# A change to a kernel

A Trainium2 kernel in raw Bass. Each change is traced through the code before it is run; then its result is given, and at the end why.

## The inputs

From the reference program:

~~~python
kernel_name = 'mk_cond_resid_d4_seqx_r4_f21a11'
~~~

The reference program's inputs, by name, type and shape:

~~~text
x: float32 [128, 64, 512]
itok_B_0_7: int32 [128]
fside_8xS_0: float32 [8, 64]
itok_B_0_3: int32 [128]
itok_B_1_198: int32 [128]
itok_B_0_6: int32 [128]
L0_cond_weights: float32 [8, 64, 64]
L1_cond_W_base: float32 [512, 512]
L1_cond_Wt: float32 [512, 512]
L1_cond_A: float32 [4, 16, 512]
L1_cond_B_w: float32 [4, 512, 16]
L1_cond_Wp: float32 [512, 512]
L1_cond_scaling: float32 [4]
L2_cond_weights: float32 [200, 64, 64]
L3_cond_W: float32 [512, 512]
L3_cond_A: float32 [8, 16, 512]
L3_cond_Bm: float32 [8, 512, 16]
L3_cond_scalings: float32 [8]
~~~

## The kernel

This version passes the check below. Parts that the changes do not touch are left out, as marked.

~~~python
from contextlib import ExitStack
import concourse.bass as bass
import numpy as np
from concourse import mybir
from concourse.alu_op_type import AluOpType as ALU
B, C, T = 128, 64, 512
NS, NC = 8, 200
E1, E3, RK = 4, 8, 16
COMBOS = E1 * E3
KT = T // 128
RB = 2 * RK
R1_ROWS, Q3_ROWS = COMBOS * RK, E3 * RK
PAIRS = B // 2
GP = 4
# ... lines 15 to 19 left out
def need(engine, semaphore, value):
    if not isinstance(value, int) or value > 0:
# ... lines 22 to 30 left out
def before_end(h, ahead, end=GROUPS):
    return not isinstance(h, int) or h + ahead < end
def group_use(h, parity):
    return (h + 2 - parity) // 2
def build(nc, x, subjects, conditions, adapters, bias, w0t, w2, wbase, w3t, wt, wpt, a1t, bwt, a3t, bmt,
          scale1, scale3, out):
    r_table = nc.dram_tensor("r_table", [2 * (R1_ROWS + Q3_ROWS), T], f32).ap()
    w2_batch = nc.dram_tensor("w2_batch", [B, C * C], f32).ap()
    ctx = ExitStack()
    with ctx:
        def sb(name, shape, dt=f32):
            return ctx.enter_context(nc.sbuf_tensor(name, shape, dt))
        def sem(name):
            return ctx.enter_context(nc.semaphore(name))
        bank = [ctx.enter_context(nc.psum_tensor(f"bank{i}", [128, 512], f32)) for i in range(8)]
        yt_ps, z_ps, out_ps, l_ps, beta_ps = bank[0:2], bank[2:4], bank[4:6], bank[6], bank[7]
        wbase_sb = sb("wbase_sb", [128, KT, T])
        n3_sb = sb("n3_sb", [128, KT, T])
        wt_sb = sb("wt_sb", [128, KT, T])
        wpt_sb = sb("wpt_sb", [128, KT, T])
        a1t_sb = sb("a1t_sb", [128, KT, E1 * RK])
        bwt_sb = sb("bwt_sb", [128, KT, E1 * RK])
        a3t_sb = sb("a3t_sb", [128, KT, E3 * RK])
        q3_sb = sb("q3_sb", [128, T])
        scale1_sb = sb("scale1_sb", [128, E1])
        scale3_sb = sb("scale3_sb", [128, 1])
        bias_sb = sb("bias_sb", [NS, 2, C])
        subj_i = sb("subj_i", [NS, B], i32)
        subj_f = sb("subj_f", [NS, B])
        cond_sb = sb("cond_sb", [B, 1], i32)
        row_i = sb("row_i", [128, 1], i32)
        row_f = sb("row_f", [128, 1])
        second = sb("second", [128, 1])
        r_row = sb("r_row", [128, 3])
        r_of_a = sb("r_of_a", [128, PAIRS])
        onehot = sb("onehot", [NS, B])
        adapters_sb = sb("adapters_sb", [128, 2, B], i32)
        combo_sb = sb("combo_sb", [128, B], i32)
        r_rows = sb("r_rows", [128, PAIRS], i32)
        w0_table = sb("w0_table", [128, NS, C])
        ident = sb("ident", [128, 128])
        ones = sb("ones", [128, 128])
        ones_r = sb("ones_r", [128, 128], f32r)
        own_half = sb("own_half", [128, 128])
        own_adapter = sb("own_adapter", [128, E3])
        q_sb = sb("q_sb", [128, KT, 2, E1 * RK])
        qn_sb = sb("qn_sb", [128, T])
        qa_sb = sb("qa_sb", [128, E3, E1 * RK])
        q3_hi = sb("q3_hi", [128, T], f32r)
        q3_lo = sb("q3_lo", [128, T], f32r)
        n13 = sb("n13", [128, KT, 2, T], f32r)
        pg_f = sb("pg_f", [128, KT, (E1 + E3) * RK])
        pg = sb("pg", [128, 2, KT, (E1 + E3) * RK], f32r)
        u_table = sb("u_table", [128, COMBOS, KT, 2, RB], f32r)
        r_f = wpt_sb[:, :, :]
# ... lines 86 to 94 stand in the diff
        bw_hi = [sb(f"bw_hi{i}", [128, GP, 128], f32r) for i in range(2)]
        bw_lo = [sb(f"bw_lo{i}", [128, GP, 128], f32r) for i in range(2)]
        l_sb = [sb(f"l_sb{i}", [128, GP, 128]) for i in range(2)]
        beta_sb = [sb(f"beta_sb{i}", [128, GP, 128]) for i in range(2)]
        r_at = [sb(f"r_at{i}", [128, 1], i32) for i in range(GP)]
        r_sb = [sb(f"r_sb{i}", [128, T], f32r) for i in range(2 * GP)]
        y_f = [sb(f"y_f{i}", [128, KT, 128]) for i in range(2)]
        y_sb = [sb(f"y_sb{i}", [128, KT, 2, 128], f32r) for i in range(2)]
        u_sb = [sb(f"u_sb{i}", [128, KT, 2, 2, RB], f32r) for i in range(2)]
        zx = [sb(f"zx{i}", [128, 256]) for i in range(2)]
        zw = [sb(f"zw{i}", [128, 256]) for i in range(2)]
        zs = [sb(f"zs{i}", [128, 128]) for i in range(2)]
# ... lines 107 to 115 stand in the diff
        w2_gathered, w2_plus_i, w2_stored = sem("w2_gathered"), sem("w2_plus_i"), sem("w2_stored")
        r_loaded = [sem(f"r_loaded{i}") for i in range(2 * GP)]
        out_stored = [sem(f"out_stored{i}") for i in range(GP)]
        table_stored = sem("table_stored")
        own_half_ready = sem("own_half_ready")
        zeroed, const_ready = sem("zeroed"), sem("const_ready")
        r_row_ready, r_rows_ready, r_at_ready = sem("r_row_ready"), sem("r_rows_ready"), sem("r_at_ready")
        w0_table_ready = sem("w0_table_ready")
# ... lines 124 to 129 stand in the diff
        pg_done, pg_f_ready, pg_hi_ready, pg_ready = sem("pg_done"), sem("pg_f_ready"), sem("pg_hi_ready"), sem("pg_ready")
        bc_done = sem("bc_done")
        dve_self, act_self, pool_self = sem("dve_self"), sem("act_self"), sem("pool_self")
        u_table_ready = sem("u_table_ready")
        w0_ready = sem("w0_ready")
        bw_f_ready, bw_hi_ready, bw_ready = sem("bw_f_ready"), sem("bw_hi_ready"), sem("bw_ready")
        ones_ready, ones_r_ready = sem("ones_ready"), sem("ones_r_ready")
        lb_done, lb_evacuated = sem("lb_done"), sem("lb_evacuated")
        yt_done, y_f_ready, y_hi_ready, y_ready = sem("yt_done"), sem("y_f_ready"), sem("y_hi_ready"), sem("y_ready")
        u_ready = sem("u_ready")
        z_done, zx_ready, zw_ready, zs_ready = sem("z_done"), sem("zx_ready"), sem("zw_ready"), sem("zs_ready")
        zm_ready, z_hi_ready, z_ready = sem("zm_ready"), sem("z_hi_ready"), sem("z_ready")
        out_done, out_copied = sem("out_done"), sem("out_copied")
        chunks = "(k p) n -> p k n"
        x_rows = x.rearrange("b c t -> (b c) t").rearrange("(g j p) t -> g p j t", j=GP, p=128)
        out_rows = out.rearrange("b c t -> (b c) t").rearrange("(q p) t -> q p t", p=128)
        block = ctx.enter_context(nc.Block())
        @block.sync
        def _(sp):
            sp.dma_start(wpt_sb[:], wpt.rearrange(chunks, p=128)).then_inc(loaded["wpt"], 16)
            sp.dma_start(bwt_sb[:], bwt.rearrange(chunks, p=128)).then_inc(loaded["bwt"], 16)
            sp.dma_start(n3_sb[:], w3t.rearrange(chunks, p=128)).then_inc(loaded["w3t"], 16)
            sp.dma_start(a3t_sb[:], a3t.rearrange(chunks, p=128)).then_inc(loaded["a3t"], 16)
            sp.dma_start(q3_sb[:], bmt).then_inc(loaded["bmt"], 16)
            sp.dma_start(wbase_sb[:], wbase.rearrange(chunks, p=128)).then_inc(loaded["wbase"], 16)
            sp.dma_start(wt_sb[:], wt.rearrange(chunks, p=128)).then_inc(loaded["wt"], 16)
            sp.dma_start(a1t_sb[:], a1t.rearrange(chunks, p=128)).then_inc(loaded["a1t"], 16)
            def fetch_w2(h, parity):
                for b in range(2):
                    half = slice(64 * b, 64 * b + 64)
                    sp.dma_start(w2_i[parity][half, :, half],
                                 w2_groups[bass.ds(h, 1), b].rearrange("o d j c -> (o d) j c")).then_inc(w2_loaded[parity], 16)
            def fetch_x(h, parity):
                sp.dma_start(x_sb[parity], x_rows[bass.ds(h, 1)].rearrange("o p j t -> (o p) j t")
                             ).then_inc(x_loaded[parity], 16)
            r_part1 = r_table[0:2 * R1_ROWS, :].rearrange("(h c p) n -> h c p n", h=2, p=128)
            q3_part2 = r_table[2 * R1_ROWS:, :].rearrange("(h p) n -> h p n", h=2)
            def store_r_table(hl, ready, r_part, q3_part):
                sp.wait_ge(ready, 5)
# ... lines 169 to 174 stand in the diff
            sp.dma_start(w2_batch[0:first, :], w2_rows[0:first, :]).then_inc(w2_first_stored, 16)
            store_r_table(0, r_hi_ready, r_hi, q3_hi)
            sp.wait_ge(zeroed, 4)
# ... lines 178 to 190 stand in the diff
                    if j == 0 and before_end(h, 1):
                        need(sp, yt_done, GP * h)
                        fetch_x(h + 1, 1 - parity)
                    if j == 1 and before_end(h, 2):
                        need(sp, lb_done, h + 1)
                        fetch_w2(h + 2, parity)
                    if j or not isinstance(h, int) or h > 0:
                        store(GP * h + j - 1, (j - 1) % GP)
            every_group(nc, EN.SP, group)
            store(PAIRS - 1, GP - 1)
            for slot in range(GP):
                sp.wait_ge(out_stored[slot], 16 * GROUPS)
        @block.tensor
        def _(pe):
            def accumulate(dst, lhs, rhs, **flags):
                for k in range(KT):
                    last = nc.tensor.matmul(dst, lhs(k), rhs(k), start=(k == 0), stop=(k == KT - 1), **flags)
                return last
            def cols(m):
                return slice(128 * m, 128 * m + 128)
            pe.wait_ge(loaded["wpt"], 16)
            pe.wait_ge(loaded["bwt"], 16)
            for m in range(KT):
                last = accumulate(bank[6][:, 64 * m:64 * m + 64], lambda k: wpt_sb[:, k, cols(m)], lambda k: bwt_sb[:, k, :])
            last.then_inc(q_done, 1)
# ... lines 216 to 226 stand in the diff
            pe.wait_ge(n1_ready, 1)
            for m in range(KT):
                last = accumulate(bank[4][:, cols(m)], lambda k: wbase_sb[:, k, cols(m)], lambda k: a3t_sb[:, k, :])
            last.then_inc(pg_done, 1)
            pe.wait_ge(loaded["wt"], 16)
            pe.wait_ge(loaded["a1t"], 16)
            for m in range(KT):
# ... lines 234 to 239 stand in the diff
                pe.wait_ge(r_f_ready, m + 1)
                accumulate(bank[m][:, :], lambda k: wbase_sb[:, k, cols(m)], lambda k: n3_sb[:, k, :]).then_inc(n13_done, 1)
            def channel_products(h, parity):
                need(pe, w0_ready, 2 * GP * (h + 1))
                need(pe, w2_loaded[parity], 32 * group_use(h, parity))
                need(pe, lb_evacuated, 2 * h)
                for j in range(GP):
                    nc.tensor.matmul(l_ps[:, cols(j)], w0_i[parity][:, j, :], w2_i[parity][:, j, :], start=True, stop=True)
                need(pe, bw_ready, h + 1)
                nc.tensor.matmul(beta_ps[:, :], ones_r[:, :], bw_hi[parity][:, :, :].rearrange("p j n -> p (j n)"),
                                 start=True, stop=False)
                nc.tensor.matmul(beta_ps[:, :], ones_r[:, :], bw_lo[parity][:, :, :].rearrange("p j n -> p (j n)"),
                                 start=False, stop=True).then_inc(lb_done, 1)
            def y_product(h, parity, j, uses):
                if j == 0:
                    need(pe, x_loaded[parity], 16 * uses)
                    need(pe, lb_evacuated, 2 * (h + 1))
                need(pe, y_f_ready, GP * h + j - 1)
                for k in range(KT):
                    last = nc.tensor.matmul(yt_ps[j % 2][:, cols(k)], x_sb[parity][:, j, cols(k)], l_sb[parity][:, j, :],
                                            start=True, stop=True)
                last.then_inc(yt_done, 1)
            n13_product(0)
            n13_product(1)
            pe.wait_ge(pg_f_ready, 2)
            pe.wait_ge(bias_cols_ready, 2)
            pe.wait_ge(ones_r_ready, 1)
            channel_products(0, 0)
            n13_product(2)
            pe.wait_ge(n13_ready, 2)
            y_product(0, 0, 0, 1)
            y_product(0, 0, 1, 1)
            n13_product(3)
            def group(h, parity):
# ... lines 274 to 279 stand in the diff
                        last = nc.tensor.matmul(z_ps[even][:, 0:256],
                                                u_sb[even][:, k, :, :, :].rearrange("p h b r -> p (h b r)"),
                                                y_sb[even][:, k, :, :].rearrange("p h n -> p (h n)"),
                                                start=(k == 0), stop=(k == KT - 1))
                    last.then_inc(z_done, 1)
                    if isinstance(h, int) and t == 0:
                        pe.wait_ge(n13_ready, KT)
                    need(pe, out_copied, t - 1)
                    for k in range(KT):
                        for yp, np_ in ((0, 0), (0, 1), (1, 0)):
                            nc.tensor.matmul(out_ps[even][:, :], y_sb[even][:, k, yp, :], n13[:, k, np_, :],
                                             start=(k == 0 and yp == 0 and np_ == 0), stop=False)
                    if j == 0 and before_end(h, 1):
                        channel_products(h + 1, 1 - parity)
                    if j < 2:
                        y_product(h, parity, j + 2, 0)
                    elif before_end(h, 1):
                        y_product(h + 1, 1 - parity, j - 2, group_use(h + 1, 1 - parity))
                    need(pe, z_ready, t + 1)
                    need(pe, r_loaded[parity * GP + j], 16 * group_use(h, parity))
                    nc.tensor.matmul(out_ps[even][:, :], z_hi[even][:, :], r_sb[parity * GP + j][:, :], start=False, stop=False)
                    nc.tensor.matmul(out_ps[even][:, :], z_lo[even][:, :], r_sb[parity * GP + j][:, :],
                                     start=False, stop=True).then_inc(out_done, 1)
            every_group(nc, EN.PE, group)
        @block.scalar
        def _(act):
            act.dma_start(scale1_sb[:, :], scale1.to_broadcast([128, E1])).then_inc(loaded["scales"], 16)
# ... lines 307 to 313 stand in the diff
                act.dma_start(w0_table[64 * copy:64 * copy + 64, :, :], w0t.rearrange("s d c -> d s c")
                              ).then_inc(loaded["w0"], 16)
            def pair_w0(h, parity, j):
                for b in range(2):
                    half = slice(64 * b, 64 * b + 64)
                    s = nc.scalar.value_load(subj_i[0:1, bass.ds(2 * (GP * h + j) + b, 1)], min_val=0, max_val=NS - 1)
                    nc.scalar.copy(w0_i[parity][half, j, half],
                                   w0_table[half, bass.ds(s, 1), :].rearrange("p o c -> p (o c)")).then_inc(w0_ready, 1)
            def bw_high(h, parity):
                need(act, bw_f_ready, h + 1)
                nc.scalar.copy(bw_hi[parity][:, :, :], bw_f[:, :, :]).then_inc(bw_hi_ready, 1)
            def n13_high(m):
                act.wait_ge(n13_done, m + 1)
                nc.scalar.copy(n13[:, m, 0, :], bank[m][:, :]).then_inc(n13_hi_ready, 1)
            act.wait_ge(ones_ready, 1)
            nc.scalar.copy(ones_r[:, :], ones[:, :]).then_inc(ones_r_ready, 1)
            act.wait_ge(q3_ready, 1)
            nc.scalar.copy(q3_hi[:, :], q3_sb[:, :]).then_inc(r_hi_ready, 1)
# ... lines 332 to 345 stand in the diff
                for k in range(KT):
                    nc.scalar.copy(
# ... lines 348 to 369 stand in the diff
                    even = j % 2
                    before = not isinstance(h, int) or t > 0
                    need(act, z_done, t + 1)
                    nc.scalar.copy(zx[even][0:64, :], z_ps[even][64:128, 0:256])
                    nc.scalar.copy(zx[even][64:128, :], z_ps[even][0:64, 0:256]).then_inc(zx_ready, 1)
                    if before_end(h, 0, GROUPS - 1) or j < GP - 1:
                        y_hi(t + 1, 1 - even)
                    if before:
                        copy_out(t - 1, 1 - even, (j - 1) % GP, (h if j else h - 1))
                    need(act, zm_ready, t + 1)
                    nc.scalar.copy(z_hi[even][:, :], zm[even][:, :]).then_inc(z_hi_ready, 1)
                    if before_end(h, 2):
                        if j == 0:
                            need(act, lb_done, h + 1)
                        pair_w0(h + 2, parity, j)
                        if j == 2:
                            bw_high(h + 2, parity)
            every_group(nc, EN.Activation, group)
            copy_out(PAIRS - 1, 1, GP - 1, GROUPS - 1)
        @block.vector
# ... lines 390 to 451 stand in the diff
                    nc.vector.tensor_scalar(r_row[rows, 0:1], second[rows, :],
                                            float(2 * R1_ROWS + hl * (Q3_ROWS - R1_ROWS) - RK),
                                            float(hl * R1_ROWS - 64 * hl - RB * b), ALU.mult, ALU.add).then_inc(r_row_ready, 1)
                    nc.vector.memset(own_half[rows, 64 * b:64 * b + 64], 1.0).then_inc(own_half_ready, 1)
                    nc.vector.memset(own_half[rows, 64 * (1 - b):64 * (1 - b) + 64], 0.0).then_inc(own_half_ready, 1)
            nc.vector.tensor_scalar(r_row[:, 1:2], second[:, :], float(RK - E1 * RK), float(E1 * RK), ALU.mult, ALU.add).then_inc(r_row_ready, 1)
            nc.vector.tensor_scalar(r_row[:, 2:3], second[:, :], float(-RK), float(RK), ALU.mult, ALU.add).then_inc(r_row_ready, 1)
# ... lines 459 to 464 stand in the diff
                for b in range(2):
                    rows = slice(64 * hl + RB * b, 64 * hl + RB * b + RB)
                    nc.vector.tensor_scalar(r_of_a[rows, :], a_by_pair[rows, :, b], r_row[rows, 1:2], r_row[rows, 0:1],
                                            ALU.mult, ALU.add).then_inc(r_row_ready, 1)
            dve.wait_ge(r_row_ready, 11)
            for hl in range(2):
                for b in range(2):
# ... lines 472 to 479 stand in the diff
            nc.vector.tensor_copy(pg_f[:, :, 0:E1 * RK], bank[6][:, 0:256].rearrange("p (m r) -> p m r", m=KT)).then_inc(pg_f_ready, 1)
            dve.wait_ge(bc_done, 1)
            by_batch = bank[7][:, 0:B].rearrange("p (q b) -> p q b", b=2)
            for b in range(2):
                nc.vector.tensor_copy(bias_cols[64 * b:64 * b + 64, :], by_batch[64 * b:64 * b + 64, :, b]).then_inc(bias_cols_ready, 1)
            dve.wait_ge(pg_hi_ready, 1)
            dve.wait_ge(pg_f_ready, 2)
            minus_hi(pg[:, 1, :, :], pg_f[:, :, :], pg[:, 0, :, :]).then_inc(pg_ready, 1)
            def n13_low(m):
                dve.wait_ge(n13_hi_ready, m + 1)
                minus_hi(n13[:, m, 1, :], bank[m][:, :], n13[:, m, 0, :]).then_inc(n13_ready, 1)
            def bw_low(h, parity):
# ... lines 492 to 508 stand in the diff
                nc.vector.tensor_copy(beta_sb[parity][:, :, :], beta_ps[:, :].rearrange("p (j n) -> p j n", j=GP)).then_inc(lb_evacuated, 1)
            def y_plus_beta(t, parity, j, h):
                if j == 0:
                    need(dve, lb_evacuated, 2 * (h + 1))
                need(dve, yt_done, t + 1)
                nc.vector.tensor_tensor(
                    y_f[j % 2][:, :, :], yt_ps[j % 2][:, :].rearrange("p (k n) -> p k n", k=KT),
                    beta_sb[parity][:, j:j + 1, :].to_broadcast([128, KT, 128]), ALU.add).then_inc(y_f_ready, 1)
            def y_lo(t, even):
                need(dve, y_hi_ready, t + 1)
                minus_hi(y_sb[even][:, :, 1, :], y_f[even][:, :, :], y_sb[even][:, :, 0, :]).then_inc(y_ready, 1)
            def gather_u(t, even):
                for b in range(2):
                    combo = nc.vector.value_load(combo_sb[0:1, bass.ds(2 * t + b, 1)], min_val=0, max_val=COMBOS - 1)
# ... lines 523 to 537 stand in the diff
                    even = j % 2
                    more = before_end(h, 0, GROUPS - 1)
                    if j < GP - 1:
                        y_plus_beta(t + 1, parity, j + 1, h)
                    elif more:
                        y_plus_beta(t + 1, 1 - parity, 0, h + 1)
                    need(dve, zx_ready, t + 1)
                    nc.vector.tensor_tensor(zw[even][:, :], z_ps[even][:, 0:256], zx[even][:, :], ALU.add).then_inc(zw_ready, 1)
                    if j < GP - 1 or more:
                        y_lo(t + 1, 1 - even)
                    need(dve, z_hi_ready, t + 1)
                    minus_hi(z_lo[even][:, :], zm[even][:, :], z_hi[even][:, :]).then_inc(z_ready, 1)
                    if j == 1 and more:
                        evacuate_lb(h + 1, 1 - parity)
                    if j < 2 or more:
                        gather_u(t + 2, even)
                    if j == 3 and before_end(h, 2):
                        bw_low(h + 2, parity)
            every_group(nc, EN.DVE, group)
        @block.gpsimd
        def _(pool):
            nc.gpsimd.memset(ident[:, :], 1.0).then_inc(pool_self, 1)
            nc.gpsimd.memset(ones[:, :], 1.0).then_inc(ones_ready, 1)
            nc.gpsimd.memset(own_adapter[:, :], 1.0).then_inc(pool_self, 1)
            pool.wait_ge(pool_self, 2)
            nc.gpsimd.affine_select(out=ident[:, :], in_=ident[:, :], compare_op=ALU.is_equal, fill=0.0, base=0,
                                    pattern=[[-1, 128]], channel_multiplier=1).then_inc(const_ready, 1)
            nc.gpsimd.iota(row_i[:, :], [[0, 1]], channel_multiplier=1).then_inc(const_ready, 1)
            nc.gpsimd.affine_select(out=own_adapter[:, :], in_=own_adapter[:, :], compare_op=ALU.is_ge, fill=0.0, base=0,
                                    pattern=[[-RK, E3]], channel_multiplier=1).then_inc(const_ready, 1)
            pool.wait_ge(const_ready, 3)
            nc.gpsimd.affine_select(out=own_adapter[:, :], in_=own_adapter[:, :], compare_op=ALU.is_ge, fill=0.0, base=RK - 1,
                                    pattern=[[RK, E3]], channel_multiplier=-1).then_inc(const_ready, 1)
            pool.wait_ge(loaded["cond"], 16)
            pool.wait_ge(loaded["wbase"], 16)
            nc.gpsimd.indirect_dma_start(w2_rows, None, w2.rearrange("s d c -> s (d c)"),
                                         bass.IndirectOffsetOnAxis(ap=cond_sb[:, 0:1], axis=0)).then_inc(w2_gathered, 16)
            def bias_times_w2(h, parity):
                need(pool, w2_loaded[parity], 32 * group_use(h, parity))
                need(pool, bw_ready, h)
                nc.gpsimd.tensor_tensor(bw_f[:, :, :], w2_i[parity][:, :, :],
                                        bias_cols[:, bass.ds(GP * h, GP)].rearrange("p (j o) -> p j o", o=1)
                                        .to_broadcast([128, GP, 128]), ALU.mult).then_inc(bw_f_ready, 1)
            def list_r(t, j):
                nc.gpsimd.tensor_copy(r_at[j][:, :], r_rows[:, bass.ds(t, 1)]).then_inc(r_at_ready, 1)
            def gather_r(parity, j):
                nc.gpsimd.indirect_dma_start(r_sb[parity * GP + j][:, :].bitcast(f32), None, r_table_rows,
                                             bass.IndirectOffsetOnAxis(ap=r_at[j][:, 0:1], axis=0)
                                             ).then_inc(r_loaded[parity * GP + j], 16)
            r_table_rows = r_table
            pool.wait_ge(r_rows_ready, 4)
            pool.wait_ge(table_stored, 16 * 2 * (E3 // 2 + 1))
# ... lines 590 to 598 left out
            def group(h, parity):
                for j in range(GP):
                    t = GP * h + j
                    even = j % 2
# ... lines 603 to 608 left out
                    nc.gpsimd.tensor_tensor(zs[even][:, :], zw[even][:, 0:128], zw[even][:, 128:256], ALU.add).then_inc(zs_ready, 1)
                    need(pool, zs_ready, t + 1)
                    nc.gpsimd.tensor_tensor(zm[even][:, :], zs[even][:, :], own_half[:, :], ALU.mult).then_inc(zm_ready, 1)
# ... lines 612 to 616 left out
def kernel(**inputs):
# ... lines 618 to 621 left out
    arrays = {
        "x": a["x"],
        "subjects": c(a["itok_B_0_7"][None]),
        "conditions": c(a["itok_B_1_198"][:, None]),
        "adapters": c(np.stack([a["itok_B_0_3"], a["itok_B_0_6"]])[None]),
        "bias": a["fside_8xS_0"],
        "w0t": c(a["L0_cond_weights"].transpose(0, 2, 1)),
        "w2": a["L2_cond_weights"],
        "wbase": a["L1_cond_W_base"],
        "w3t": c(a["L3_cond_W"].T),
        "wt": a["L1_cond_Wt"],
        "wpt": c(a["L1_cond_Wp"].T),
        "a1t": c(a["L1_cond_A"].reshape(E1 * RK, T).T),
        "bwt": c(a["L1_cond_B_w"].transpose(1, 0, 2).reshape(T, E1 * RK)),
        "a3t": c(a["L3_cond_A"].reshape(E3 * RK, T).T),
        "bmt": c(a["L3_cond_Bm"].transpose(0, 2, 1).reshape(E3 * RK, T)),
        "scale1": c(a["L1_cond_scaling"][None]),
        "scale3": c(np.repeat(a["L3_cond_scalings"], RK)[:, None]),
# ... lines 640 to 642 left out
    args.append(nc.dram_tensor("out", (B, C, T), f32, kind="ExternalOutput").ap())
# ... lines 644 to 646 left out
~~~

## The check

Each version is built for the chip and then run in the instruction-level simulator with its race detector on. The run must end, and the outputs must be finite and agree with the reference within bounds. A version can fail by a data race, a semaphore race, a deadlock, NaN or inf, wrong values, a read of memory that it has not written, or a refusal by the build. The simulator fills memory that was never written with NaN and refuses most reads of bytes that still belong to an earlier tile. The race detector takes semaphore waits and drains, with what follows from them, as order. Queue order serves between TensorE's matmuls and transposes, except in the row-tile case below; on another engine it does not order a compute instruction's write after an earlier compute instruction's read, whatever the distance. It also counts as data races, when nothing orders them, two engines on one PSUM bank and 32-partition quadrant, reads included; two matmuls from different row tiles of one tiling mode into one bank and quadrant; and two Pool instructions in which different Q7 cores both read or both write the same 16 partitions, the cores being counted from each operand's start partition. A wait on an engine's compute instruction covers its earlier compute instructions. Most reads of SBUF or PSUM bytes last written under another tensor's name are refused, padding included.

## Change 1, to the kernel above

~~~diff
--- before.py
+++ after.py
@@ -86,9 +86,9 @@
         r_hi = u_table[:, 0:8, :, :, :].rearrange("p m k h r -> p (m k h r)").rearrange("p (a n) -> p a n", n=T)
         r_lo = u_table[:, 8:16, :, :, :].rearrange("p m k h r -> p (m k h r)").rearrange("p (a n) -> p a n", n=T)
         bias_cols = sb("bias_cols", [128, PAIRS])
-        x_both = sb("x_both", [128, 2, GP, T])
-        x_sb = [x_both[:, i, :, :] for i in range(2)]
-        w2_rows = x_both[:, :, :, :].rearrange("p i j t -> p (i j t)")
+        late = sb("late", [128, 2, GP, T])
+        w2_rows = late[:, :, :, :].rearrange("p i j t -> p (i j t)")
+        x_sb = [sb("x_sb0", [128, GP, T])[:, :, :], late[:, 0, :, :]]
         w0_i = [sb(f"w0_i{i}", [128, GP, 128]) for i in range(2)]
         w2_i = [sb(f"w2_i{i}", [128, GP, 128]) for i in range(2)]
         bw_f = sb("bw_f", [128, GP, 128])
@@ -107,9 +107,9 @@
         zm = [sb(f"zm{i}", [128, 128]) for i in range(2)]
         z_hi = [sb(f"z_hi{i}", [128, 128], f32r) for i in range(2)]
         z_lo = [sb(f"z_lo{i}", [128, 128], f32r) for i in range(2)]
-        out_sb = [sb(f"out_sb{i}", [128, T]) for i in range(GP)]
+        out_sb = [late[:, 1, i, :] for i in range(GP)]
         loaded = {n: sem("loaded_" + n) for n in
-                  ("wpt", "bwt", "w3t", "a3t", "bmt", "wbase", "wt", "a1t", "scales", "bias", "adapters", "cond", "w0")}
+                  ("wpt", "bwt", "w3t", "a3t", "bmt", "wbase", "wt", "a1t", "scales", "bias", "subjects", "adapters", "cond", "w0")}
         x_loaded = [sem(f"x_loaded{i}") for i in range(2)]
         w2_loaded = [sem(f"w2_loaded{i}") for i in range(2)]
         w2_first_stored = sem("w2_first_stored")
@@ -124,6 +124,7 @@
         combo_ready, onehot_ready, bias_cols_ready = sem("combo_ready"), sem("onehot_ready"), sem("bias_cols_ready")
         n3_ready, q3_ready, n1_ready = sem("n3_ready"), sem("q3_ready"), sem("n1_ready")
         q_done, q_ready = sem("q_done"), sem("q_ready")
+        qa_done, qa_ready = sem("qa_done"), sem("qa_ready")
         qn_done, qn_ready = sem("qn_done"), sem("qn_ready")
         r_done, r_f_ready, r_hi_ready, r_lo_ready = sem("r_done"), sem("r_f_ready"), sem("r_hi_ready"), sem("r_lo_ready")
         n13_done, n13_hi_ready, n13_ready = sem("n13_done"), sem("n13_hi_ready"), sem("n13_ready")
@@ -169,6 +170,8 @@
                 for ac in range(E3 // 2):
                     sp.dma_start(r_part1[hl, ac], r_part[:, ac, :].bitcast(f32)).then_inc(table_stored, 16)
                 sp.dma_start(q3_part2[hl], q3_part[:].bitcast(f32)).then_inc(table_stored, 16)
+            sp.wait_ge(loaded["wt"], 16)
+            fetch_x(0, 0)
             w2_groups = w2_batch.rearrange("(g j b) (d c) -> g b d j c", j=GP, b=2, c=C)
             first = 2 * 2 * GP
             sp.wait_ge(w2_plus_i, 1)
@@ -178,13 +181,12 @@
             sp.wait_ge(w2_first_stored, 16)
             fetch_w2(0, 0)
             fetch_w2(1, 1)
+            store_r_table(1, r_lo_ready, r_lo, q3_lo)
             sp.dma_start(w2_batch[first:B, :], w2_rows[first:B, :]).then_inc(w2_stored, 16)
-            store_r_table(1, r_lo_ready, r_lo, q3_lo)
             sp.wait_ge(w2_stored, 16)
-            fetch_x(0, 0)
             def store(t, slot):
                 need(sp, out_copied, t + 1)
-                sp.dma_start(out_rows[bass.ds(t, 1)].rearrange("o p t -> (o p) t"), out_sb[slot][:, :]
+                sp.dma_start(out_rows[bass.ds(t, 1)].rearrange("o p t -> (o p) t"), out_sb[slot]
                              ).then_inc(out_stored[slot], 16)
             def group(h, parity):
                 for j in range(GP):
@@ -216,11 +218,11 @@
             pe.wait_ge(n3_ready, 1)
             pe.wait_ge(loaded["a3t"], 16)
             pe.wait_ge(q_ready, 1)
-            accumulate(bank[5][:, 0:64], lambda k: a3t_sb[:, k, :], lambda k: q_sb[:, k, 0, :])
+            accumulate(bank[5][:, 0:64], lambda k: a3t_sb[:, k, :], lambda k: q_sb[:, k, 0, :]).then_inc(qa_done, 1)
             accumulate(bank[7][:, :], lambda k: q_sb[:, k, :, :].rearrange("p a b -> p (a b)"), lambda k: n3_sb[:, k, :]
                        ).then_inc(qn_done, 1)
             pe.wait_ge(q3_ready, 1)
-            pe.wait_ge(qn_ready, 2)
+            pe.wait_ge(qa_ready, 1)
             for ac in range(E3 // 2):
                 nc.tensor.matmul(bank[ac][:, :], qa_sb[:, 2 * ac:2 * ac + 2, :].rearrange("p a b -> p (a b)"),
                                  q3_sb[:, :], start=True, stop=True).then_inc(r_done, 1)
@@ -234,6 +236,8 @@
                 last = accumulate(bank[6][:, 64 * m:64 * m + 64], lambda k: wt_sb[:, k, cols(m)], lambda k: a1t_sb[:, k, :])
             last.then_inc(pg_done, 1)
             pe.wait_ge(onehot_ready, 1)
+            pe.wait_ge(loaded["bias"], 32)
+            pe.wait_ge(qn_ready, 1)
             nc.tensor.matmul(bank[7][:, 0:B], bias_sb[:, :, :].rearrange("s a d -> s (a d)"), onehot[:, :],
                              start=True, stop=True).then_inc(bc_done, 1)
             def n13_product(m):
@@ -274,6 +278,8 @@
                 for j in range(GP):
                     t = GP * h + j
                     even = j % 2
+                    if isinstance(h, int) and t == 0:
+                        pe.wait_ge(n13_ready, 3)
                     need(pe, y_ready, t + 1)
                     need(pe, u_ready, 2 * (t + 1))
                     for k in range(KT):
@@ -307,7 +313,7 @@
             act.dma_start(scale3_sb[:, :], scale3).then_inc(loaded["scales"], 16)
             act.dma_start(cond_sb[:, :], conditions).then_inc(loaded["cond"], 16)
             act.dma_start(adapters_sb[:, :, :], adapters.to_broadcast([128, 2, B])).then_inc(loaded["adapters"], 16)
-            act.dma_start(subj_i[:, :], subjects.to_broadcast([NS, B])).then_inc(loaded["bias"], 16)
+            act.dma_start(subj_i[:, :], subjects.to_broadcast([NS, B])).then_inc(loaded["subjects"], 16)
             for copy in range(2):
                 act.dma_start(bias_sb[:, copy, :], bias).then_inc(loaded["bias"], 16)
             for copy in range(2):
@@ -332,14 +338,16 @@
             for ac in range(E3 // 2):
                 act.wait_ge(r_f_ready, ac + 1)
                 nc.scalar.copy(r_hi[:, ac, :], r_f[:, ac, :]).then_inc(r_hi_ready, 1)
-            act.wait_ge(pg_f_ready, 2)
-            nc.scalar.copy(pg[:, 0, :, :], pg_f[:, :, :]).then_inc(pg_hi_ready, 1)
-            n13_high(0)
-            act.wait_ge(loaded["bias"], 48)
+            act.wait_ge(loaded["subjects"], 16)
             act.wait_ge(w0_table_ready, 1)
             act.wait_ge(zeroed, 4)
             for j in range(GP):
                 pair_w0(0, 0, j)
+            act.wait_ge(pg_f_ready, 2)
+            nc.scalar.copy(pg[:, 0, :, :], pg_f[:, :, :]).then_inc(pg_hi_ready, 1)
+            n13_high(0)
+            n13_high(1)
+            bw_high(0, 0)
             act.wait_ge(pg_ready, 1)
             act.wait_ge(table_stored, 16 * 2 * (E3 // 2 + 1))
             for hl in range(2):
@@ -348,22 +356,20 @@
                         u_table[:, :, k, hl, 0:RK].rearrange("p (a e) r -> p a e r", e=E1),
                         pg[:, hl, k, 0:E1 * RK].rearrange("p (o e r) -> p o e r", o=1, e=E1).to_broadcast([128, E3, E1, RK])
                     ).then_inc(u_table_ready, 1)
-            n13_high(1)
-            bw_high(0, 0)
             n13_high(2)
-            for j in range(GP):
-                pair_w0(1, 1, j)
-            n13_high(3)
-            act.wait_ge(bw_ready, 1)
-            bw_high(1, 1)
             def y_hi(t, even):
                 need(act, y_f_ready, t + 1)
                 nc.scalar.copy(y_sb[even][:, :, 0, :], y_f[even][:, :, :]).then_inc(y_hi_ready, 1)
             def copy_out(t, even, slot, stores):
                 need(act, out_done, t + 1)
                 need(act, out_stored[slot], 16 * stores)
-                nc.scalar.copy(out_sb[slot][:, :], out_ps[even][:, :]).then_inc(out_copied, 1)
+                nc.scalar.copy(out_sb[slot], out_ps[even][:, :]).then_inc(out_copied, 1)
             y_hi(0, 0)
+            n13_high(3)
+            for j in range(GP):
+                pair_w0(1, 1, j)
+            bw_high(1, 1)
+            act.wait_ge(w2_stored, 16)
             def group(h, parity):
                 for j in range(GP):
                     t = GP * h + j
@@ -390,62 +396,13 @@
         def _(dve):
             def minus_hi(out_lo, value, hi):
                 return nc.vector.tensor_tensor(out_lo, value, hi.bitcast(f32), ALU.subtract)
-            dve.wait_ge(const_ready, 4)
-            dve.wait_ge(loaded["w3t"], 16)
-            for k in range(KT):
-                diag = slice(128 * k, 128 * k + 128)
-                last = nc.vector.tensor_tensor(n3_sb[:, k, diag], n3_sb[:, k, diag], ident[:, :], ALU.add)
-            last.then_inc(n3_ready, 1)
-            dve.wait_ge(q_done, 1)
-            dve.wait_ge(loaded["scales"], 32)
-            for copy in range(2):
-                last = nc.vector.tensor_tensor(
-                    q_sb[:, :, copy, :].rearrange("p m (e r) -> p m e r", e=E1),
-                    bank[6][:, 0:256].rearrange("p (m e r) -> p m e r", m=KT, e=E1),
-                    scale1_sb[:, :].rearrange("p (o e i) -> p o e i", o=1, i=1).to_broadcast([128, KT, E1, RK]), ALU.mult)
-            last.then_inc(q_ready, 1)
-            dve.wait_ge(loaded["bmt"], 16)
-            nc.vector.tensor_scalar(q3_sb[:, :], q3_sb[:, :], scale3_sb[:, 0:1], None, ALU.mult).then_inc(q3_ready, 1)
-            dve.wait_ge(qn_done, 1)
-            nc.vector.tensor_tensor(
-                qa_sb[:, :, :], bank[5][:, 0:64].rearrange("p (o r) -> p o r", o=1).to_broadcast([128, E3, E1 * RK]),
-                own_adapter[:, :].rearrange("p (a o) -> p a o", o=1).to_broadcast([128, E3, E1 * RK]),
-                ALU.mult).then_inc(qn_ready, 1)
-            nc.vector.tensor_copy(qn_sb[:, :], bank[7][:, :]).then_inc(qn_ready, 1)
-            dve.wait_ge(loaded["wbase"], 16)
-            for k in range(KT):
-                diag = slice(128 * k, 128 * k + 128)
-                last = nc.vector.tensor_tensor(wbase_sb[:, k, diag], wbase_sb[:, k, diag], ident[:, :], ALU.add)
-            last.then_inc(n1_ready, 1)
-            dve.wait_ge(qn_ready, 2)
-            for ac in range(E3 // 2):
-                dve.wait_ge(r_done, ac + 1)
-                nc.vector.tensor_tensor(r_f[:, ac, :], bank[ac][:, :], qn_sb[:, :], ALU.add).then_inc(r_f_ready, 1)
-            dve.wait_ge(r_hi_ready, 1)
-            minus_hi(q3_lo[:, :], q3_sb[:, :], q3_hi[:, :]).then_inc(r_lo_ready, 1)
-            for ac in range(E3 // 2):
-                dve.wait_ge(r_hi_ready, ac + 2)
-                minus_hi(r_lo[:, ac, :], r_f[:, ac, :], r_hi[:, ac, :]).then_inc(r_lo_ready, 1)
             for i in range(2):
                 nc.vector.memset(w0_i[i][:, :, :], 0.0).then_inc(zeroed, 1)
                 nc.vector.memset(w2_i[i][:, :, :], 0.0).then_inc(zeroed, 1)
-            dve.wait_ge(loaded["bias"], 48)
-            nc.vector.tensor_copy(subj_f[:, :], subj_i[:, :]).then_inc(dve_self, 1)
+            dve.wait_ge(const_ready, 4)
             nc.vector.tensor_copy(row_f[:, :], row_i[:, :]).then_inc(dve_self, 1)
+            nc.vector.reduce_sum(second[:, :], own_adapter[:, 1:E3:2], axis=mybir.AxisListType.X).then_inc(dve_self, 1)
             dve.wait_ge(dve_self, 2)
-            nc.vector.tensor_scalar(onehot[:, :], subj_f[:, :], row_f[0:NS, :], None, ALU.is_equal).then_inc(onehot_ready, 1)
-            dve.wait_ge(loaded["adapters"], 16)
-            nc.vector.scalar_tensor_tensor(combo_sb[:, :], adapters_sb[:, 1, :], float(E1), adapters_sb[:, 0, :],
-                                           ALU.mult, ALU.add).then_inc(combo_ready, 1)
-            dve.wait_ge(loaded["w0"], 32)
-            for copy in range(2):
-                half = slice(64 * copy, 64 * copy + 64)
-                table = w0_table[half, :, :]
-                last = nc.vector.tensor_tensor(table, table, ident[half, half].rearrange("p (o c) -> p o c", o=1)
-                                               .to_broadcast([64, NS, C]), ALU.add)
-            last.then_inc(w0_table_ready, 1)
-            nc.vector.reduce_sum(second[:, :], own_adapter[:, 1:E3:2], axis=mybir.AxisListType.X).then_inc(dve_self, 1)
-            dve.wait_ge(dve_self, 3)
             for hl in range(2):
                 for b in range(2):
                     rows = slice(64 * hl + RB * b, 64 * hl + RB * b + RB)
@@ -459,6 +416,14 @@
             dve.wait_ge(r_row_ready, 6)
             nc.vector.tensor_tensor(r_row[:, 0:1], r_row[:, 0:1], row_f[:, :], ALU.add).then_inc(r_row_ready, 1)
             dve.wait_ge(r_row_ready, 7)
+            dve.wait_ge(loaded["w3t"], 16)
+            for k in range(KT):
+                diag = slice(128 * k, 128 * k + 128)
+                last = nc.vector.tensor_tensor(n3_sb[:, k, diag], n3_sb[:, k, diag], ident[:, :], ALU.add)
+            last.then_inc(n3_ready, 1)
+            dve.wait_ge(loaded["adapters"], 16)
+            nc.vector.scalar_tensor_tensor(combo_sb[:, :], adapters_sb[:, 1, :], float(E1), adapters_sb[:, 0, :],
+                                           ALU.mult, ALU.add).then_inc(combo_ready, 1)
             a_by_pair = adapters_sb[:, 1, :].rearrange("p (q b) -> p q b", b=2)
             e_by_pair = adapters_sb[:, 0, :].rearrange("p (q b) -> p q b", b=2)
             for hl in range(2):
@@ -472,8 +437,50 @@
                     rows = slice(64 * hl + RB * b, 64 * hl + RB * b + RB)
                     nc.vector.scalar_tensor_tensor(r_rows[rows, :], e_by_pair[rows, :, b], r_row[rows, 2:3], r_of_a[rows, :],
                                                    ALU.mult, ALU.add).then_inc(r_rows_ready, 1)
+            dve.wait_ge(q_done, 1)
+            dve.wait_ge(loaded["scales"], 32)
+            for copy in range(2):
+                last = nc.vector.tensor_tensor(
+                    q_sb[:, :, copy, :].rearrange("p m (e r) -> p m e r", e=E1),
+                    bank[6][:, 0:256].rearrange("p (m e r) -> p m e r", m=KT, e=E1),
+                    scale1_sb[:, :].rearrange("p (o e i) -> p o e i", o=1, i=1).to_broadcast([128, KT, E1, RK]), ALU.mult)
+            last.then_inc(q_ready, 1)
+            dve.wait_ge(loaded["bmt"], 16)
+            nc.vector.tensor_scalar(q3_sb[:, :], q3_sb[:, :], scale3_sb[:, 0:1], None, ALU.mult).then_inc(q3_ready, 1)
+            dve.wait_ge(qa_done, 1)
+            nc.vector.tensor_tensor(
+                qa_sb[:, :, :], bank[5][:, 0:64].rearrange("p (o r) -> p o r", o=1).to_broadcast([128, E3, E1 * RK]),
+                own_adapter[:, :].rearrange("p (a o) -> p a o", o=1).to_broadcast([128, E3, E1 * RK]),
+                ALU.mult).then_inc(qa_ready, 1)
+            dve.wait_ge(loaded["subjects"], 16)
+            nc.vector.tensor_copy(subj_f[:, :], subj_i[:, :]).then_inc(dve_self, 1)
+            dve.wait_ge(dve_self, 3)
+            nc.vector.tensor_scalar(onehot[:, :], subj_f[:, :], row_f[0:NS, :], None, ALU.is_equal).then_inc(onehot_ready, 1)
+            dve.wait_ge(loaded["wbase"], 16)
+            for k in range(KT):
+                diag = slice(128 * k, 128 * k + 128)
+                last = nc.vector.tensor_tensor(wbase_sb[:, k, diag], wbase_sb[:, k, diag], ident[:, :], ALU.add)
+            last.then_inc(n1_ready, 1)
+            dve.wait_ge(qn_done, 1)
+            nc.vector.tensor_copy(qn_sb[:, :], bank[7][:, :]).then_inc(qn_ready, 1)
+            dve.wait_ge(loaded["w0"], 32)
+            for copy in range(2):
+                half = slice(64 * copy, 64 * copy + 64)
+                table = w0_table[half, :, :]
+                last = nc.vector.tensor_tensor(table, table, ident[half, half].rearrange("p (o c) -> p o c", o=1)
+                                               .to_broadcast([64, NS, C]), ALU.add)
+            last.then_inc(w0_table_ready, 1)
+            dve.wait_ge(qn_ready, 1)
+            for ac in range(E3 // 2):
+                dve.wait_ge(r_done, ac + 1)
+                nc.vector.tensor_tensor(r_f[:, ac, :], bank[ac][:, :], qn_sb[:, :], ALU.add).then_inc(r_f_ready, 1)
             dve.wait_ge(w2_gathered, 16)
             nc.vector.tensor_scalar(w2_rows[:, 0:C * C:C + 1], w2_rows[:, 0:C * C:C + 1], 1.0, None, ALU.add).then_inc(w2_plus_i, 1)
+            dve.wait_ge(r_hi_ready, 1)
+            minus_hi(q3_lo[:, :], q3_sb[:, :], q3_hi[:, :]).then_inc(r_lo_ready, 1)
+            for ac in range(E3 // 2):
+                dve.wait_ge(r_hi_ready, ac + 2)
+                minus_hi(r_lo[:, ac, :], r_f[:, ac, :], r_hi[:, ac, :]).then_inc(r_lo_ready, 1)
             dve.wait_ge(pg_done, 1)
             nc.vector.tensor_copy(pg_f[:, :, E1 * RK:], bank[4][:, :].rearrange("p (m r) -> p m r", m=KT)).then_inc(pg_f_ready, 1)
             dve.wait_ge(pg_done, 2)
@@ -492,17 +499,8 @@
                 need(dve, bw_hi_ready, h + 1)
                 minus_hi(bw_lo[parity][:, :, :], bw_f[:, :, :], bw_hi[parity][:, :, :]).then_inc(bw_ready, 1)
             n13_low(0)
-            dve.wait_ge(pg_ready, 1)
-            dve.wait_ge(table_stored, 16 * 2 * (E3 // 2 + 1))
-            for hl in range(2):
-                for k in range(KT):
-                    nc.vector.tensor_copy(
-                        u_table[:, :, k, hl, RK:RB].rearrange("p (a e) r -> p a e r", e=E1),
-                        pg[:, hl, k, E1 * RK:].rearrange("p (a o r) -> p a o r", o=1, r=RK).to_broadcast([128, E3, E1, RK])
-                    ).then_inc(u_table_ready, 1)
             n13_low(1)
             bw_low(0, 0)
-            n13_low(2)
             def evacuate_lb(h, parity):
                 need(dve, lb_done, h + 1)
                 nc.vector.tensor_copy(l_sb[parity][:, :, :], l_ps[:, :].rearrange("p (j n) -> p j n", j=GP)).then_inc(lb_evacuated, 1)
@@ -523,15 +521,24 @@
                     nc.vector.tensor_copy(
                         u_sb[even][:, :, :, b, :],
                         u_table[:, bass.ds(combo, 1), :, :, :].rearrange("p o k h r -> p (o k) h r")).then_inc(u_ready, 1)
+            evacuate_lb(0, 0)
+            dve.wait_ge(pg_ready, 1)
+            dve.wait_ge(table_stored, 16 * 2 * (E3 // 2 + 1))
+            for hl in range(2):
+                for k in range(KT):
+                    nc.vector.tensor_copy(
+                        u_table[:, :, k, hl, RK:RB].rearrange("p (a e) r -> p a e r", e=E1),
+                        pg[:, hl, k, E1 * RK:].rearrange("p (a o r) -> p a o r", o=1, r=RK).to_broadcast([128, E3, E1, RK])
+                    ).then_inc(u_table_ready, 1)
+            y_plus_beta(0, 0, 0, 0)
             dve.wait_ge(combo_ready, 1)
             dve.wait_ge(u_table_ready, 4 * KT)
-            evacuate_lb(0, 0)
             gather_u(0, 0)
+            y_lo(0, 0)
+            n13_low(2)
+            n13_low(3)
             gather_u(1, 1)
-            n13_low(3)
             bw_low(1, 1)
-            y_plus_beta(0, 0, 0, 0)
-            y_lo(0, 0)
             def group(h, parity):
                 for j in range(GP):
                     t = GP * h + j
~~~

### Trace

1. Hunks in order.
- `late` [128,2,4,512] replaces `x_both`. `w2_rows` covers all of it; `x_sb[1]` is `late[:,0]`, and `x_sb[0]` is a new tensor `x_sb0`.
- `out_sb[i]` becomes `late[:,1,i,:]`. `subjects` joins `loaded`.
- New semaphores `qa_done`, `qa_ready`.
- SP: `fetch_x(0,0)` moves early; `store_r_table(1)` goes before the second w2 store; the store's source is now `out_sb[slot]`.
- PE: `qa_done` on bank 5; waits on `qa_ready`, bias 32, `qn_ready` 1; new `n13_ready` 3 before z at t=0.
- ACT: subjects semaphore; `pair_w0(0,0)`, `n13_high(1)`, `bw_high(0,0)` earlier; `y_hi(0,0)` before `n13_high(3)` and `pair_w0(1,1)`; new `w2_stored` wait.
- DVE: the setup is reordered; the u_table fill comes after `evacuate_lb(0,0)`.

2. Space. `x_both` (16 KiB) plus four `out_sb` (8 KiB) becomes `late` (16 KiB) plus `x_sb0` (8 KiB). There is no growth. `late[:,1,i,:]` is a [128,512] access pattern with dim 0 as partitions, legal for the ACT write and the DMA.

3. `late`: can `x_sb[1]` be loaded over live w2 rows? The first such load is `fetch_x(1,1)` in group 0, j=0. SP runs `sp.wait_ge(w2_stored, 16)` before the group, and waited on `w2_first_stored` before issuing the second store. Both DMA reads are done. The DVE increment of the diagonal precedes both stores through `w2_plus_i`.

4. Can ACT write `out_sb` over partitions 0-15 while the first store reads them? ACT waits only on `w2_stored`. That DMA was issued by SP after `sp.wait_ge(w2_first_stored, 16)`, so the first store follows transitively. The first `copy_out` comes after `act.wait_ge(w2_stored, 16)`. Later reuse is held by `out_stored[slot]`. x and out occupy disjoint halves, and all views carry the name `late`.

5. `fetch_x(0,0)` writes `x_sb0`, which nothing else aliases. `x_loaded[0]` reaches 16 there; the next increment, `fetch_x(2,0)`, needs `yt_done` 4.

6. Counts on `loaded`. Subjects has one DMA: 16. Bias has two copies: 32. `bias_sb` lost its cover through the old 48 wait ahead of `onehot`; PE now has `pe.wait_ge(loaded["bias"], 32)`. DVE and ACT wait for subjects 16 before reading `subj_i`.

7. qa/qn split. PE marks bank 5 with `qa_done`; DVE reads bank 5 while PE writes bank 7, a different bank. PE takes `qa_ready` before reading `qa_sb`. Is bank 7 overwritten by the bias product before the qn copy? `pe.wait_ge(qn_ready, 1)` stands before that matmul. DVE's own read of `qn_sb` has `dve.wait_ge(qn_ready, 1)`. The count is now one increment, and both printed waits use 1.

8. DVE head. `const_ready` 4 covers `row_i`, `ident`, `own_adapter`. `dve_self`: row_f 1, second 2, wait 2; subj_f 3, wait 3 before `onehot`. `r_row_ready`: four in the loop, two more make 6, the add makes 7, four `r_of_a` make 11; waits 6, 7, 11 agree. `combo_sb` and the pair views follow `adapters` 16. `q_sb` still follows `q_done` and scales 32. r_f writes `wpt_sb` after `q_done`. The memsets have no alias, and `zeroed` 4 is waited for by SP and ACT.

9. r_hi/r_lo alias `u_table`. ACT and DVE fill it only after `table_stored` 160 (2×5×16). Each store waits for 5 of `r_hi_ready` or `r_lo_ready`, so the DVE reads of r_hi finished first.

10. Deadlock in setup. DVE reaches r_lo after `w2_plus_i`; this needs `w2_gathered` (Pool: cond, wbase) and r_hi from ACT, which precedes ACT's w0 wait. `w0_table_ready` precedes r_f on DVE and needs only the DMA. SP can then store both tables with no need of PE's later work. ACT's `bw_high(0,0)` now stands before its `table_stored` wait; Pool, which stops for `table_stored` before the left-out prologue, gets it from SP, not from ACT's later code. The Pool lines 590-598 are left out, but the old ACT order already needed both first bias products before `y_hi(0,0)`, so before any group work.

11. Prologue by hand:
- PE n13_product 0, 1.
- ACT pg hi, n13_high 0, 1.
- DVE pg lo, n13_low 0, 1, then bw_low(0,0) gives `bw_ready` 1.
- PE channel_products(0): `w0_ready` 8, `w2_loaded[0]` 32, `bw_ready` 1; gives `lb_done` 1.
- DVE evacuates, `lb_evacuated` 2.
- PE n13_product(2), `n13_ready` 2, y_product 0 and 1, n13_product(3).
- ACT's eight u_table copies, n13_high(2); DVE's eight, giving 16.
- DVE y_plus_beta(0) takes `yt_done` 1; ACT y_hi(0); DVE gather_u(0), y_lo(0), n13_low(2).
- ACT n13_high(3) has `n13_done` 4; DVE n13_low(3).
- ACT bw_high(1,1), DVE bw_low(1,1). No cycle appears.

12. Does dropping `act.wait_ge(bw_ready, 1)` expose `bw_f`? Pool rewrites it after `need(pool, bw_ready, h)` with h=1, and ACT waits for `bw_f_ready` 2. `bw_hi[1]` is a separate buffer.

13. PSUM banks. z at t=0 writes bank 2, while n13_low(2) now runs after y_lo(0): a conflict? PE first takes `n13_ready` 3, and each low follows its high. Bank 3 is first used by z at t=1, after PE's `pe.wait_ge(n13_ready, KT)` at t=0. Banks 0 and 1 go to yt after `n13_ready` 2. Banks 6 and 7 are released by `pg_f_ready` 2 and `bias_cols_ready` 2; bank 4 by `pg_f_ready`, bank 5 by `qa_ready`. The Trainium skill's PSUM page makes two engines on one bank and quadrant a collision; each pair here has a wait.

14. Same-engine reads on DVE. The Trainium skill's VectorE page says the pipeline drain does not make a read after write safe. `beta_sb` is read after `lb_evacuated` 2, `u_table` after `u_table_ready` 16, `y_f` in y_lo after `y_hi_ready`, r_f after `r_hi_ready`. Each has its wait.

15. Middle and last groups. A middle j in group h copies t-1 into slot (j-1)%4 after `out_stored`, and SP stores it after `out_copied`. x parity 1 is reloaded after `yt_done` GP*h as before. The last `copy_out(PAIRS-1)` uses slot 3 with the same counts. Nothing in the steady loop lost a wait.

16. Weighing: no fault was found. The riskiest new access is ACT's write of `out_sb` into the bytes of `w2_rows`, closed by `act.wait_ge(w2_stored, 16)` together with SP's earlier `w2_first_stored` wait. Next comes bank 2 at t=0, closed by `pe.wait_ge(n13_ready, 3)`. What risk is left lies in the left-out Pool prologue. The forecast is that the version passes.

Verdict before the run: it passes the check (chance of passing: 88 in 100).

### Result

The version passed the check.

## Why change 1 passed

A near version failed with a data race:

~~~text
PsumBankConflict: PSUM bank conflict (core 0): PE WRITE(bank2) and the earlier DVE READ(bank2) both use PSUM bank 2, partitions 0-31, and nothing orders them: the earlier instruction is DVE instruction #80 and engine PE is only synchronized with DVE instructions through #79.
Prior Instruction I-2602 : DVE TensorTensor wait:S[n13_hi_ready]>=3 out=[dt.float32r@n13_set+2560:[[4096, 128], [1, 512]]] in=[dt.float32@bank2_set:[[512, 128], [1, 512]], dt.float32@n13_set+2048:[[4096, 128], [1, 512]]] op=AluOpType.subtract  update:S[n13_ready]++1
[cut]
~~~

From that version to this one:

~~~diff
--- before.py
+++ after.py
@@ -279,4 +279,6 @@
                     t = GP * h + j
                     even = j % 2
+                    if isinstance(h, int) and t == 0:
+                        pe.wait_ge(n13_ready, 3)
                     need(pe, y_ready, t + 1)
                     need(pe, u_ready, 2 * (t + 1))
~~~

The easiest place to break was PSUM bank 2. `z_ps` is `bank[2:4]`, so the z matmuls at t = 0 write the bank that `n13_low(2)` reads.

Before the change, `n13_low(2)` stood ahead of `y_lo(0, 0)` on DVE. PE's `need(pe, y_ready, t + 1)` therefore covered it as an earlier DVE instruction. The change puts `y_lo(0, 0)` first, so `y_ready` 1 and `u_ready` 2 no longer reach that read.

`pe.wait_ge(n13_ready, 3)` does: `n13_low` 0, 1 and 2 make the count 3, and the third stands behind ACT's `n13_high(2)` through `n13_hi_ready` 3.

The near version differs only by lacking this guard and its wait. Its message names the pair: I-2602 waits for `n13_hi_ready` 3, reads `bank2_set` and writes n13 at offset 2560 (2 x 1024 + 512), which is `n13_low(2)`. It is DVE #80, and PE is synchronized only through #79, by the code's order likely `y_lo(0, 0)`.

The deciding rule, two engines on one bank and quadrant with nothing ordering them, is in the message and on the Trainium skill's PSUM page. The passing run covers the simulator; a chip run is not run.

The trace in hindsight. The forecast was right. Step 13 decided it: it asked whether z at t = 0 meets the delayed `n13_low(2)` on bank 2 and closed that with `n13_ready` 3. The near version's message confirms the question.

One statement in step 10 is too narrow: `w0_table_ready` "needs only the DMA". On DVE it also stands behind `dve.wait_ge(qn_done, 1)` and `const_ready` 4. No cycle follows, since PE gives `qn_done` after `q_ready` and `n3_ready`, both earlier on DVE.

The other counts hold on recount: 160 for `table_stored`, 16 for `u_table_ready`, 11 for `r_row_ready`. Step 10 leaned on the left-out Pool prologue; the pass settles that doubt and the `late` aliasing for the simulator.

To carry over. When a PSUM read is moved behind the instruction whose semaphore the bank's next writer waits on, check that the writer also waits on a count that includes the moved read.
